# A change to a kernel

A Trainium2 kernel in raw Bass. Each change is traced through the code before it is run; then its result is given, and at the end why.

## The inputs

From the reference program:

~~~python
kernel_name = 'mk_perceiver_d1_seqx_r2_924c67'
~~~

The reference program's inputs, by name, type and shape:

~~~text
x: float32 [16, 128, 512]
ctx_1024: float32 [16, 2048, 512]
L0_xattn_wq: float32 [512, 512]
L0_xattn_bq: float32 [512]
L0_xattn_wk: float32 [512, 512]
L0_xattn_bk: float32 [512]
L0_xattn_wv: float32 [512, 512]
L0_xattn_bv: float32 [512]
L0_xattn_wo: float32 [512, 512]
L0_xattn_bo: float32 [512]
L0_attn_ln1_scale: float32 [512]
L0_attn_ln1_bias: float32 [512]
L0_attn_wq: float32 [512, 16, 32]
L0_attn_wk: float32 [512, 16, 32]
L0_attn_wv: float32 [512, 16, 32]
L0_attn_wo: float32 [16, 32, 512]
L0_attn_ln2_scale: float32 [512]
L0_attn_ln2_bias: float32 [512]
L0_attn_w1: float32 [512, 2048]
L0_attn_b1: float32 [2048]
L0_attn_w2: float32 [2048, 512]
L0_attn_b2: float32 [512]
L0_ffn_w_gate: float32 [1408, 512]
L0_ffn_w_up: float32 [1408, 512]
L0_ffn_w_down: float32 [512, 1408]
~~~

## The kernel

This version passes the check below. Parts that the changes do not touch are left out, as marked.

~~~python
import numpy as np
import concourse.bass as bass
from concourse import mybir
from contextlib import ExitStack
F32 = mybir.dt.float32
F32R = mybir.dt.float32r
ACT = mybir.ActivationFunctionType
ALU = mybir.AluOpType
AX = mybir.AxisListType
P = 128
B, S, D = 16, 128, 512
KEYS = 2048
NH, DH = 16, 32
DC = D // P
HG = P // DH
KC = 512
NKC = KEYS // KC
KT = KEYS // P
TPC = KC // P
MT = 4
START = 1
# ... lines 22 to 40 left out
def looped(nc, eng, start, end):
    return nc.Fori(start, end, engines=[eng.engine], hint_back_edge=True)
# ... lines 43 to 47 left out
def norm_stats(dve, src, st, eps, chain, before, var_ready):
# ... lines 49 to 51 left out
    dve.tensor_reduce(st[:, 6:8], halves[:, 1:3], AX.X, ALU.add).then_inc(chain, 1)
# ... lines 53 to 55 left out
    dve.tensor_scalar(st[:, 7:8], st[:, 7:8], 1.0 / D, eps, ALU.mult, ALU.add).then_inc(chain, 1)
    dve.tensor_scalar(st[:, 10:11], st[:, 10:11], st[:, 10:11], 0.25, ALU.mult, ALU.mult).then_inc(chain, 1)
    dve.wait_ge(chain, before + 6)
    dve.tensor_tensor(st[:, 9:10], st[:, 7:8], st[:, 10:11], ALU.add).then_inc(var_ready, 1)
def q_phase(nc, x, wq, bq, ident, q_all):
    scale = float(DH) ** -0.5
    with ExitStack() as stack:
# ... lines 63 to 84 left out
        x_v = x.rearrange("(m j) p d -> m p j d", j=MT)
        q_v = q_all.rearrange("(m j) g p s -> m g p j s", j=MT)
        NM = B // MT
# ... lines 88 to 136 left out
        def _(dve):
# ... lines 138 to 143 left out
            def normalise(m):
                dve.wait_ge(rstd_ready, START + m + 1)
                dve.wait_ge(turned, START + m * MT)
                for j in range(MT):
                    dve.tensor_scalar(y_t[:, j], x_t[:, j], st[:, j, 8:9], rstd[:, j:j + 1],
                                      ALU.subtract, ALU.mult).then_inc(y_ready, 1)
            def macro(m, last=False):
                for j in range(MT):
                    dve.wait_ge(yT_hi, START + m * MT + (j + 1))
                    hi = yT[0][:, :, j * S:(j + 1) * S]
                    dve.tensor_tensor(yT[1][:, :, j * S:(j + 1) * S], tr[:, j].rearrange("p (c s) -> p c s", c=DC),
                                      hi.bitcast(F32), ALU.subtract).then_inc(yT_ready, 1)
                if not last:
                    stats(m + 1)
                    normalise(m + 1)
            stats(0)
            normalise(0)
            for c in range(DC):
                dve.wait_ge(w_hi, START + c + 1)
                dve.tensor_tensor(w[1][:, c], w_raw[:, c], w[0][:, c].bitcast(F32), ALU.subtract).then_inc(w_ready, 1)
            with looped(nc, dve, 0, NM - 1) as m:
                macro(m)
            macro(NM - 1, last=True)
        @block.tensor
        def _(pe):
            pe.wait_ge(loaded, START + 48)
            with looped(nc, pe, 0, NM) as m:
                for j in range(MT):
                    pe.wait_ge(y_ready, START + m * MT + (j + 1))
                    pe.wait_ge(yT_ready, START + m * MT)
                    for c in range(DC):
                        t = pe.transpose(tr[:, j, c * P:(c + 1) * P], y_t[:, j, c * P:(c + 1) * P], id_t[:])
                    t.then_inc(turned, 1)
                pe.wait_ge(yT_ready, START + m * MT + MT)
                pe.wait_ge(w_ready, START + DC)
                pe.wait_ge(q_ready, START + m * DC)
                for g in range(DC):
                    for c in range(DC):
                        mm = split_matmul(pe, pr[:, g], [k[:, c, g * P:(g + 1) * P] for k in w],
                                          [k[:, c] for k in yT], c == 0, c == DC - 1)
                    mm.then_inc(projected, 1)
def await_count(eng, sem, value):
    if not isinstance(value, int) or value > 0:
        eng.wait_ge(sem, START + value)
def cross_phase(nc, ctx, wk, bk, wv, bv, ident, q_all, attT):
    NS = NKC * DC
    ADDS = NS - DC
    def items(s):
        if s < DC:
            return [("k", 0, s)]
        c, half = divmod(s - DC, DC)
        if half < 2:
            return [("v", c, 2 * half), ("v", c, 2 * half + 1)]
        return [("k", c + 1, 2 * half - 4), ("k", c + 1, 2 * half - 3)]
    with ExitStack() as stack:
        sc = Scope(nc, stack, "x")
        k_t = sc.sb("k", [P, DC, KEYS])
        v_t = sc.sb("v", [P, KT, D])
        wk_t = [sc.sb(f"wk{k}", [P, DC, D], F32R) for k in range(2)]
        wv_t = [sc.sb(f"wv{k}", [P, DC, D], F32R) for k in range(2)]
        ctx_raw = sc.sb("ctx_raw", [P, DC, KC])
        ctx_t = [sc.sb(f"ctx{k}", [P, 2, DC, KC], F32R) for k in range(2)]
        probsT = sc.sb("probsT", [P, 2, HG, TPC, S])
        pairs = sc.sb("pairs", [P, HG, 2, S])
        total = sc.sb("total", [P, DC, HG, S])
        part = sc.sb("part", [P, HG, S])
        q_max = sc.sb("q_max", [P, DC, S])
        q_t = sc.sb("q", [P, DC, S])
        pick = sc.sb("pick", [P, DC, P], F32R)
        recip = sc.sb("recip", [P, D])
        out_t = sc.sb("out", [P, D])
        id_t = sc.sb("id", [P, P])
        shift_in = sc.sb("shift_in", [P, P])
        shift = sc.sb("shift", [P, S], F32R)
        ones = sc.sb("ones", [P, DH])
        one = sc.sb("one", [P, 1, 1])
        maxima = sc.sb("maxima", [P, NKC, NH])
        neg_max = sc.sb("neg_max", [P, NH])
        pick_col = sc.sb("pick_col", [P, DC])
        bk_t, bv_t = sc.sb("bk", [P, DC]), sc.sb("bv", [P, DC])
        scores = sc.ps("scores", [P, HG, KC])
        acc = sc.ps("acc", [P, DC, S])
        proj = sc.ps("proj", [P, 2, KC])
        den = sc.ps("den", [P, DC, S])
        loaded, w_hi, w_ready, set_up = sc.sem("loaded"), sc.sem("w_hi"), sc.sem("w_ready"), sc.sem("set_up")
        picked = sc.sem("picked")
        ctx_loaded, ctx_hi, ctx_ready = sc.sem("ctx_loaded"), sc.sem("ctx_hi"), sc.sem("ctx_ready")
        q_max_loaded, q_loaded = sc.sem("q_max_loaded"), sc.sem("q_loaded")
        k_done, k_ready = sc.sem("k_done"), sc.sem("k_ready")
        v_done, v_ready = sc.sem("v_done"), sc.sem("v_ready")
        m_done, maxed, negated, shift_cols = sc.sem("m_done"), sc.sem("maxed"), sc.sem("negated"), sc.sem("shift_cols")
        turned, shift_ready = sc.sem("turned"), sc.sem("shift_ready")
        scored, exped, pv_done = sc.sem("scored"), sc.sem("exped"), sc.sem("pv_done")
        paired, summed, added, den_done = sc.sem("paired"), sc.sem("summed"), sc.sem("added"), sc.sem("den_done")
        recip_ready, normed, out_ready, stored = (
            sc.sem("recip_ready"), sc.sem("normed"), sc.sem("out_ready"), sc.sem("stored"))
        def rows(j):
# ... lines 241 to 246 stand in the diff
            def load_ctx(n, c):
                await_count(sp, ctx_ready, n * NKC + c)
                sp.dma_start(ctx_raw[:], ctx[n][c]).then_inc(ctx_loaded, 16)
            def load_q_max(n):
                await_count(sp, m_done, n * NS)
                sp.dma_start(q_max[:], q_all[n].rearrange("g p s -> p g s")).then_inc(q_max_loaded, 16)
            def load_q(i):
                await_count(sp, scored, i * NS)
                sp.dma_start(q_t[:], q_all[i].rearrange("g p s -> p g s")).then_inc(q_loaded, 16)
            def store(i):
                sp.wait_ge(out_ready, START + (i + 1))
                sp.dma_start(attT[i], out_t[:]).then_inc(stored, 16)
            def macro(i, ahead=True):
                load_ctx(i + 1, 1)
                load_q_max(i + 1)
                load_ctx(i + 1, 2)
                load_ctx(i + 1, 3)
                if ahead:
                    load_ctx(i + 2, 0)
                load_q(i + 1)
                store(i)
            sp.dma_start(probsT[:, 0].rearrange("p j t s -> p (j t s)"), wk.rearrange("p c n -> p (c n)")).then_inc(loaded, 16)
            load_ctx(0, 0)
            load_q_max(0)
            load_q(0)
            for c in range(1, NKC):
                load_ctx(0, c)
            load_ctx(1, 0)
            with looped(nc, sp, 0, B - 2) as i:
                macro(i)
            macro(B - 2, ahead=False)
            store(B - 1)
            sp.wait_ge(stored, START + 16 * B)
        @block.gpsimd
        def _(pool):
            def split_ctx(n, c):
                pool.wait_ge(ctx_loaded, START + (n * NKC + c + 1) * 16)
                await_count(pool, v_done, n * KT + (c - 1) * TPC)
                pool.tensor_tensor(ctx_t[0][:, c % 2], ctx_raw[:], one[:].to_broadcast([P, DC, KC]),
                                   ALU.mult).then_inc(ctx_hi, 1)
# ... lines 287 to 305 stand in the diff
                pool.tensor_tensor(out_t[:].rearrange("p (g s) -> p g s", g=DC),
# ... lines 307 to 316 stand in the diff
                add_bias(i)
            pool.memset(one[:], 1.0).then_inc(set_up, 1)
            pool.memset(ones[:], 1.0).then_inc(set_up, 1)
            pool.memset(shift_in[:], 0.0).then_inc(set_up, 1)
            pool.wait_ge(set_up, START + 3)
            for c in range(NKC):
                split_ctx(0, c)
            split_ctx(1, 0)
            pool.wait_ge(loaded, START + 16 * 5)
# ... lines 326 to 332 stand in the diff
                if kind == "k":
                    act.wait_ge(k_done, START + n * NS + (c * DC + t + 1))
                    act.activation(k_t[:, t, cols(c, KC)], proj[:, t % 2], ACT.Identity,
                                   bias=bk_t[:, t:t + 1]).then_inc(k_ready, 1)
                else:
                    act.wait_ge(v_done, START + n * KT + (c * TPC + t + 1))
                    act.activation(v_t[:, c * TPC + t, :], proj[:, t % 2], ACT.Copy).then_inc(v_ready, 1)
            def exp(i, s):
                act.wait_ge(scored, START + i * NS + (s + 1))
                act.wait_ge(pv_done, START + i * NS + max(s - 1, 0))
                act.wait_ge(paired, START + i * NS + max(s - 1, 0))
                act.activation(probsT[:, s % 2].rearrange("p j t s -> p (j t s)"),
                               scores[:].rearrange("p j n -> p (j n)"), ACT.Exp).then_inc(exped, 1)
            def copy_shift(n):
# ... lines 347 to 361 stand in the diff
            act.dma_start(id_t[:], ident).then_inc(loaded, 16)
            act.wait_ge(loaded, START + 16 * 5)
            for raw, w in ((probsT[:, 0].rearrange("p j t s -> p (j t s)"), wk_t), (total[:].rearrange("p g j s -> p (g j s)"), wv_t)):
                act.activation(w[0][:].rearrange("p c n -> p (c n)"), raw, ACT.Copy).then_inc(w_hi, 1)
            act.wait_ge(w_ready, START + 2)
# ... lines 367 to 375 stand in the diff
        @block.vector
        def _(dve):
            def maximum(n, m):
                c, g = divmod(m, DC)
                dve.wait_ge(m_done, START + n * NS + (m + 1))
                dve.tensor_reduce(maxima[:, c, cols(g, HG)], scores[:], AX.X, ALU.max).then_inc(maxed, 1)
            def negate(n):
                dve.wait_ge(maxed, START + n * NS + NS)
                dve.tensor_reduce(neg_max[:], maxima[:].rearrange("p c h -> p h c"), AX.X, ALU.max,
                                  negate=True).then_inc(negated, 1)
                dve.wait_ge(negated, START + (n + 1))
                await_count(dve, turned, n)
                by_row = neg_max[:].rearrange("p (g j) -> p j g", g=DC)
                slots = shift_in[:].rearrange("p (j r) -> p j r", r=DH)
                dve.tensor_copy(slots[:, :, 0:2 * DC:2].bitcast(F32R), by_row).then_inc(shift_cols, 1)
                dve.wait_ge(shift_cols, START + 2 * n + 1)
                dve.tensor_tensor(slots[:, :, 1:2 * DC:2], by_row, slots[:, :, 0:2 * DC:2],
                                  ALU.subtract).then_inc(shift_cols, 1)
            def normalise(i):
                dve.wait_ge(den_done, START + (i + 1))
                dve.wait_ge(out_ready, START + i)
                dve.reciprocal(recip[:], den[:].rearrange("p g s -> p (g s)")).then_inc(recip_ready, 1)
# ... lines 398 to 408 stand in the diff
                dve.wait_ge(w_hi, START + k + 1)
                dve.tensor_tensor(w[1][:].rearrange("p c n -> p (c n)"), raw,
                                  w[0][:].rearrange("p c n -> p (c n)").bitcast(F32), ALU.subtract).then_inc(w_ready, 1)
            for g in range(DC):
                dve.tensor_reduce(pick_col[:, g:g + 1], id_t[:].rearrange("p (j r) -> p j r", r=DH)[:, :, 2 * g:2 * g + 2],
                                  AX.XY, ALU.add).then_inc(picked, 1)
                dve.wait_ge(picked, START + 2 * g + 1)
                dve.tensor_copy(pick[:, g], pick_col[:, g:g + 1].to_broadcast([P, P])).then_inc(picked, 1)
            dve.wait_ge(set_up, START + 3)
            for c in range(NKC):
                for g in range(DC):
                    maximum(0, c * DC + g)
# ... lines 421 to 427 stand in the diff
                if kind == "k":
                    if t == 0:
                        pe.wait_ge(ctx_ready, START + n * NKC + (c + 1))
                    if t >= 2:
                        pe.wait_ge(k_ready, START + n * NS + (c * DC + t - 1))
                    else:
                        await_count(pe, v_ready, n * KT + ((c - 1) * TPC + t + 3))
                    for d in range(DC):
                        mm = split_matmul(pe, proj[:, t % 2], [w[:, d, cols(t, P)] for w in wk_t],
                                          [x[:, c % 2, d] for x in ctx_t], d == 0, d == DC - 1)
                    mm.then_inc(k_done, 1)
                else:
                    if t >= 2:
                        pe.wait_ge(v_ready, START + n * KT + (c * TPC + t - 1))
                    else:
                        pe.wait_ge(k_ready, START + n * NS + (c * DC + t + 3))
                    for d in range(DC):
                        mm = split_matmul(pe, proj[:, t % 2], [x[:, c % 2, d, cols(t, P)] for x in ctx_t],
                                          [w[:, d] for w in wv_t], d == 0, d == DC - 1)
                    mm.then_inc(v_done, 1)
            def top(n, m):
                c, g = divmod(m, DC)
                pe.wait_ge(k_ready, START + n * NS + (m + 1))
                if m == 0:
                    pe.wait_ge(q_max_loaded, START + (n + 1) * 16)
                for j in range(HG):
                    mm = pe.matmul(scores[:, j], q_max[rows(j), g], k_t[rows(j), g, cols(c, KC)], start=True, stop=True)
                mm.then_inc(m_done, 1)
            def score(i, s):
                c, g = divmod(s, DC)
                if s == 0:
                    pe.wait_ge(q_loaded, START + (i + 1) * 16)
                    pe.wait_ge(shift_ready, START + (i + 1))
                for j in range(HG):
                    pe.matmul(scores[:, j], pick[rows(j), g],
                              shift[rows(j)].rearrange("p (o s) -> p o s", o=1).to_broadcast([DH, TPC, S]),
                              start=True, stop=False)
                for t in range(TPC):
                    for j in range(HG):
                        mm = pe.matmul(scores[:, j, cols(t, S)], k_t[rows(j), g, cols(c * TPC + t, P)],
                                       q_t[rows(j), g], start=False, stop=t == TPC - 1)
                mm.then_inc(scored, 1)
            def weigh(i, s):
                c, g = divmod(s, DC)
                pe.wait_ge(exped, START + i * NS + (s + 1))
                if s == 0:
                    pe.wait_ge(normed, START + i)
                if g == 0:
                    pe.wait_ge(v_ready, START + i * KT + (c + 1) * TPC)
                for t in range(TPC):
                    for j in range(HG):
                        mm = pe.matmul(acc[rows(j), g], v_t[:, c * TPC + t, cols(g * HG + j, DH)], probsT[:, s % 2, j, t],
                                       start=s == 0 and t == 0, stop=s == NS - 1 and t == TPC - 1)
                mm.then_inc(pv_done, 1)
            def denominators(i):
                pe.wait_ge(added, START + (i + 1) * ADDS)
                pe.wait_ge(recip_ready, START + i)
                for j in range(HG):
                    mm = pe.matmul(den[rows(j)], ones[:], total[:, :, j], start=True, stop=True)
                mm.then_inc(den_done, 1)
            def turn(n):
# ... lines 489 to 494 stand in the diff
                    elif s:
                        pe.wait_ge(exped, START + i * NS + s)
                    score(i, s)
                    if s:
                        weigh(i, s - 1)
                    todo = items(s) if own else []
                    for it in todo[:1]:
                        item(i + 1, *it)
                    if own and s >= DC:
                        pe.wait_ge(exped, START + i * NS + (s + 1))
# ... lines 505 to 521 stand in the diff
            for c in range(NKC):
# ... lines 523 to 532 stand in the diff
PRODUCT_ORDER = (2, 3, 0, 1)
UNROLL = 4
class Tile:
    def __init__(self, n, k):
        self.n, self.k = n, k
    def back(self, d):
        return Tile(self.n + (self.k - d) // UNROLL, (self.k - d) % UNROLL)
    def count(self, per=1, plus=0):
        return self.n * (UNROLL * per) + (self.k * per + plus)
    def ring(self, n):
        return self.k % n
    def exists(self):
        return not isinstance(self.n, int) or 0 <= self.n < B // UNROLL
def pipeline(nc, eng, step, depth):
    for k in range(UNROLL):
        step(Tile(0, k))
    with looped(nc, eng, 1, B // UNROLL) as n:
        for k in range(UNROLL):
            step(Tile(n, k))
    for k in range(depth):
        step(Tile(B // UNROLL, k))
def self_phase(nc, att, x, wo, bo, ln1, w_qkv, wo2, ln2, ident, resid, y2):
    eps_k = 0.001
    with ExitStack() as stack:
        sc = Scope(nc, stack, "s")
        weights = (wo, *w_qkv, wo2)
        w_raw = sc.sb("w_raw", [P, 2, DC, D])
        w_t = [[sc.sb(f"w{n}_{k}", [P, DC, D], F32R) for k in range(2)] for n in range(len(weights))]
        rows = {name: sc.sb(name, [P, D]) for name in ("bo", "s1", "b1", "s2", "b2")}
        id_t = sc.sb("id", [P, P])
        causal = sc.sb("causal", [P, S])
        ones = sc.sb("ones", [P, DH])
        half = sc.sb("half", [P, 1])
        att_t = sc.sb("att", [P, 2, D])
        x_t = sc.sb("x", [P, 2, D])
        xbo = sc.sb("xbo", [P, 2, D])
        attT = [sc.sb(f"attT{k}", [P, D], F32R) for k in range(2)]
        x1 = sc.sb("x1", [P, D])
        u = sc.sb("u", [P, UNROLL, D])
        xu = sc.sb("xu", [P, UNROLL, D])
        yn = sc.sb("yn", [P, D])
        ys = sc.sb("ys", [P, D])
        y = sc.sb("y", [P, 2, D])
        yT = [sc.sb(f"yT{k}", [P, D], F32R) for k in range(2)]
        phi_q, relu_k = sc.sb("phi_q", [P, D]), sc.sb("relu_k", [P, D])
        v_t = sc.sb("v", [P, 2, D])
        qT, kT = sc.sb("qT", [P, D]), sc.sb("kT", [P, D])
        am = sc.sb("am", [P, HG, DC, S])
        rden, an = sc.sb("rden", [P, D]), sc.sb("an", [P, D])
        anT = [sc.sb(f"anT{k}", [P, D], F32R) for k in range(2)]
        xm = sc.sb("xm", [P, D])
        zn, zs = sc.sb("zn", [P, D]), sc.sb("zs", [P, D])
        z_out, r_out = sc.sb("z_out", [P, 2, D]), sc.sb("r_out", [P, 2, D])
        st = sc.sb("st", [P, 3, 12])
        rstd = sc.sb("rstd", [P, 3])
        bank = [sc.ps(f"bank{k}", [P, D]) for k in range(8)]
        wload = [sc.sem(f"wload{k}") for k in range(2)]
        w_hi, w_ready, rows_loaded = sc.sem("w_hi"), sc.sem("w_ready"), sc.sem("rows")
        set_up = sc.sem("set_up")
        att_loaded = [sc.sem(f"att_loaded{k}") for k in range(2)]
        x_loaded = [sc.sem(f"x_loaded{k}") for k in range(2)]
        xbo_ready, attT_hi, attT_lo, m1 = (sc.sem(n) for n in ("xbo_ready", "attT_hi", "attT_lo", "m1"))
        x1_ready, u_ready, xu_ready = sc.sem("x1_ready"), sc.sem("u_ready"), sc.sem("xu_ready")
        linked = [sc.sem(f"linked{k}") for k in range(3)]
        var = [sc.sem(f"var{k}") for k in range(3)]
        rstd_ready = [sc.sem(f"rstd{k}") for k in range(3)]
        yn_ready, ys_ready, y_ready = sc.sem("yn"), sc.sem("ys"), sc.sem("y_ready")
        t2, yT_hi, yT_lo, qkv = sc.sem("t2"), sc.sem("yT_hi"), sc.sem("yT_lo"), sc.sem("qkv")
        q_ready, k_ready, v_ready = sc.sem("q_ready"), sc.sem("k_ready"), sc.sem("v_ready")
        t3, qT_ready, kT_ready = sc.sem("t3"), sc.sem("qT_ready"), sc.sem("kT_ready")
        a_done, am_ready, nd = sc.sem("a_done"), sc.sem("am_ready"), sc.sem("nd")
        rden_ready, an_ready, anT_hi, anT_lo = (sc.sem(n) for n in ("rden", "an_ready", "anT_hi", "anT_lo"))
        m3, xm_ready, r_ready, zn_ready, zs_ready, z_ready = (
            sc.sem(n) for n in ("m3", "xm", "r_ready", "zn", "zs", "z_ready"))
        z_stored = [sc.sem(f"z_stored{k}") for k in range(2)]
        r_stored = [sc.sem(f"r_stored{k}") for k in range(2)]
        att_v, x_v, resid_v, y2_v = (a.rearrange("(n k) s d -> n k s d", k=UNROLL) for a in (att, x, resid, y2))
        def weights_behind(s):
            if isinstance(s.n, int) and s.n == 0 and s.k < 2:
                return ((1, 2, 3), (4,))[s.k]
# ... lines 613 to 615 left out
        def _(sp):
# ... lines 617 to 638 left out
            for k in range(2):
                sp.wait_ge(r_stored[k], START + 8 * B)
                sp.wait_ge(z_stored[k], START + 8 * B)
        @block.gpsimd
        def _(pool):
# ... lines 644 to 653 left out
            def step(s):
                if s.exists():
                    pool.wait_ge(x_loaded[s.ring(2)], START + s.back(s.ring(2)).count(8, 16))
                    await_count(pool, x1_ready, s.count(plus=-1))
                    pool.tensor_tensor(xbo[:, s.ring(2)], x_t[:, s.ring(2)], rows["bo"][:],
                                       ALU.add).then_inc(xbo_ready, 1)
                if s.exists():
                    rsqrt(0, s)
                    pool.wait_ge(u_ready, START + s.count(plus=1))
                    pool.tensor_tensor(xu[:, s.k], x1[:], u[:, s.k], ALU.add).then_inc(xu_ready, 1)
# ... lines 664 to 668 left out
                    pool.tensor_tensor(y[:, s.ring(2)], ys[:], rows["b1"][:], ALU.add).then_inc(y_ready, 1)
                e = s.back(3)
                if e.exists():
# ... lines 672 to 676 left out
                    pool.tensor_tensor(z_out[:, e.ring(2)], zs[:], rows["b2"][:], ALU.add).then_inc(z_ready, 1)
# ... lines 678 to 711 left out
        def _(dve):
# ... lines 713 to 715 left out
            def normalise(k, dst, src, s, done):
                dve.wait_ge(rstd_ready[k], START + s.count(plus=1))
                dve.tensor_scalar(dst, src, st[:, k, 8:9], rstd[:, k:k + 1], ALU.subtract,
                                  ALU.mult).then_inc(done, 1)
# ... lines 720 to 731 left out
            def step(s):
# ... lines 733 to 756 left out
                if s.exists():
# ... lines 758 to 760 left out
                    dve.tensor_tensor(x1[:], bank[2][:], xbo[:, s.ring(2)], ALU.add).then_inc(x1_ready, 1)
                    dve.wait_ge(x1_ready, START + s.count(plus=1))
                    stats(0, x1[:], s)
                    normalise(0, u[:, s.k], x1[:], s, u_ready)
# ... lines 765 to 767 left out
                    normalise(1, yn[:], u[:, s.k], s, yn_ready)
                e = s.back(1)
                if e.exists():
                    dve.wait_ge(qkv, START + e.count(3, 1))
                    dve.tensor_scalar(phi_q[:], bank[0][:], 0.0, eps_k, ALU.max, ALU.add).then_inc(q_ready, 1)
# ... lines 773 to 777 left out
                if e.exists():
                    dve.wait_ge(m3, START + e.count(plus=1))
                    dve.tensor_tensor(xm[:], bank[2][:], u[:, e.k], ALU.add).then_inc(xm_ready, 1)
                    dve.wait_ge(xu_ready, START + e.count(plus=1))
                    await_count(dve, r_stored[e.ring(2)], e.back(e.ring(2)).count(8))
                    dve.tensor_tensor(r_out[:, e.ring(2)], bank[2][:], xu[:, e.k], ALU.add).then_inc(r_ready, 1)
# ... lines 784 to 786 left out
                    normalise(2, zn[:], xm[:], e, zn_ready)
                e = s.back(1)
                if e.exists():
                    dve.wait_ge(t3, START + e.count(2, 2))
                    dve.tensor_scalar(kT[:], bank[6][:], eps_k, None, ALU.add).then_inc(kT_ready, 1)
# ... lines 792 to 795 left out
        def _(pe):
# ... lines 797 to 818 left out
            def step(s):
# ... lines 820 to 843 left out
                if e.exists():
                    pe.wait_ge(anT_hi, START + e.count(plus=1))
                    pe.wait_ge(anT_lo, START + e.count(plus=1))
                    pe.wait_ge(x1_ready, START + (s.count(plus=1) if s.exists() else B))
# ... lines 848 to 883 left out
QPER = QPIECES // (B // MT)
# ... lines 885 to 899 left out
def to_grid(dve, z, mag, chain, before, done):
# ... lines 901 to 905 left out
    dve.scalar_tensor_tensor(out=z, in0=mag, scalar=1.5 * 2.0 ** 22, in1=z, op0=ALU.mult,
                             op1=ALU.add).then_inc(chain, 1)
    dve.wait_ge(chain, before + 3)
    dve.scalar_tensor_tensor(out=z, in0=mag, scalar=-1.5 * 2.0 ** 22, in1=z, op0=ALU.mult,
                             op1=ALU.add).then_inc(done, 1)
# ... lines 911 to 919 left out
def mlp_phase(nc, y2, w1, b1, w2, b2, ident, w_ff, resid, x2, wq_ff):
    with ExitStack() as stack:
# ... lines 922 to 944 left out
        NM = B // MT
# ... lines 946 to 955 left out
        def _(sp):
# ... lines 957 to 960 left out
            def macro(m, first=False, last=False):
                if not first:
                    sp.wait_ge(out_ready, START + m * MT)
                    sp.dma_start(r_t[:], r_v[m]).then_inc(r_loaded, 16)
                    sp.dma_start(x2_v[m - 1], out_t[:]).then_inc(stored, 16)
                for f in range(FT):
                    if first and f + 2 < FT:
                        load_weights(f + 2)
                    if f < QPER:
                        await_count(sp, ff_ready, m * QPER + max(f - 1, 0))
                        sp.dma_start(ff_src[:, f % 2], ff_v[m][f]).then_inc(ff_loaded[f % 2], 16)
                    if f == 1 and not last:
                        sp.wait_ge(turned, START + m * MT + MT)
                        sp.dma_start(y_t[:], y_v[m + 1]).then_inc(y_loaded, 16)
                    if 1 <= f <= QPER:
                        sp.wait_ge(ff_ready, START + m * QPER + f)
                        sp.dma_start(ffq_v[m][f - 1], ff_dst[:, (f - 1) % 2]).then_inc(ff_stored[(f - 1) % 2], 16)
# ... lines 978 to 984 left out
            macro(0, first=True)
            with looped(nc, sp, 1, NM - 1) as m:
                macro(m)
            macro(NM - 1, last=True)
# ... lines 989 to 994 left out
        def _(pool):
# ... lines 996 to 1000 left out
            with looped(nc, pool, 0, NM) as m:
                pool.wait_ge(r_loaded, START + m * 16 + 16)
                for j in range(MT):
                    pool.tensor_tensor(r_t[:, j], r_t[:, j], b2_t[:], ALU.add).then_inc(rb_ready, 1)
        @block.scalar
        def _(act):
# ... lines 1007 to 1014 left out
            def macro(m, first=False, last=False):
                for f in range(FT):
                    if first and 1 <= f < FT - 1:
                        split_weights(f + 1)
                    act.wait_ge(hid_done, START + m * FT + (f + 1))
                    act.wait_ge(h_lo, START + m * FT + max(f - 1, 0))
                    act.activation(hf[:, f % 2], hid[:, f % 2], ACT.Gelu_apprx_tanh,
                                   bias=b1_t[:, f:f + 1]).then_inc(gelu_done, 1)
                    act.wait_ge(gelu_done, START + m * FT + (f + 1))
                    act.activation(hT[0][:, f % 2], hf[:, f % 2], ACT.Copy).then_inc(h_hi, 1)
                if not last:
                    for j in range(MT):
                        input_hi(m + 1, j)
# ... lines 1028 to 1032 left out
            macro(0, first=True)
            with looped(nc, act, 1, NM - 1) as m:
                macro(m)
            macro(NM - 1, last=True)
        @block.vector
        def _(dve):
# ... lines 1039 to 1042 left out
            def macro(m, last=False):
                for f in range(FT):
                    dve.wait_ge(h_hi, START + m * FT + (f + 1))
                    dve.tensor_tensor(hT[1][:, f % 2], hf[:, f % 2], hT[0][:, f % 2].bitcast(F32),
                                      ALU.subtract).then_inc(h_lo, 1)
                    if f < QPER:
                        q = m * QPER + f
                        dve.wait_ge(ff_loaded[f % 2], START + m * 16 * ((QPER + 1 - f % 2) // 2) + 16 * (f // 2 + 1))
                        dve.wait_ge(ff_stored[f % 2], START + m * 16 * ((QPER + 1 - f % 2) // 2) + 16 * (f // 2))
                        quantise(dve, ff_dst[:, f % 2], ff_src[:, f % 2], ff_mag[:], sc4, QW, q_chain,
                                 START + q * QLINKS, rounded, START + q).then_inc(ff_ready, 1)
                if not last:
                    for j in range(MT):
                        input_lo(m + 1, j)
                dve.wait_ge(rb_ready, START + m * MT + MT)
                dve.wait_ge(stored, START + m * 16)
                for j in range(MT):
                    dve.wait_ge(acc_done, START + m * MT + (j + 1))
                    dve.tensor_tensor(out_t[:, j], acc[:, j], r_t[:, j], ALU.add).then_inc(out_ready, 1)
            for j in range(MT):
                input_lo(0, j)
            macro(0)
            with looped(nc, dve, 1, NM - 1) as m:
                macro(m)
            macro(NM - 1, last=True)
        @block.tensor
        def _(pe):
            pe.wait_ge(loaded, START + 48)
            def turn(m, j):
                pe.wait_ge(y_loaded, START + m * 16 + 16)
                pe.wait_ge(yT_lo, START + m * MT + max(j - 1, 0))
                for c in range(DC):
                    mm = pe.transpose(tr[:, j % 2, c * P:(c + 1) * P], y_t[:, j, c * P:(c + 1) * P], id_t[:])
                mm.then_inc(turned, 1)
            def macro(m, first=False, last=False):
                def hidden(f):
                    if first:
                        pe.wait_ge(w_ready, START + 2 * f + 2)
                    pe.wait_ge(gelu_done, START + m * FT + max(f - 1, 0))
                    for c in range(DC):
                        mm = split_matmul(pe, hid[:, f % 2], [w[:, c, f * P:(f + 1) * P] for w in w1_t],
                                          [a[:, c] for a in yT], c == 0, c == DC - 1)
                    mm.then_inc(hid_done, 1)
                def output(f):
                    pe.wait_ge(h_lo, START + m * FT + (f + 1))
                    if f == 0:
                        pe.wait_ge(out_ready, START + m * MT)
                    for j in range(MT):
                        mm = split_matmul(pe, acc[:, j], [a[:, f % 2, j * S:(j + 1) * S] for a in hT],
                                          [w[:, f] for w in w2_t], f == 0, f == FT - 1)
                        if f == FT - 1:
                            mm.then_inc(acc_done, 1)
                pe.wait_ge(yT_lo, START + m * MT + MT)
                hidden(0)
                for f in range(1, FT):
                    hidden(f)
                    if f == FT - 1 and not last:
                        turn(m + 1, 0)
                        turn(m + 1, 1)
                    output(f - 1)
                if not last:
                    turn(m + 1, 2)
                    turn(m + 1, 3)
                output(FT - 1)
            for j in range(MT):
                turn(0, j)
            macro(0, first=True)
            with looped(nc, pe, 1, NM - 1) as m:
                macro(m)
            macro(NM - 1, last=True)
FC = FF // P
CHUNKS = ((0, 512), (512, 512), (1024, 384))
def ffn_phase(nc, x2, wq_ff, ident, out):
    with ExitStack() as stack:
# ... lines 1117 to 1165 left out
        x_v, out_v = (a.rearrange("(n k) s d -> n k s d", k=UNROLL) for a in (x2, out))
# ... lines 1167 to 1171 left out
        def _(sp):
# ... lines 1173 to 1185 left out
            for k in range(2):
                sp.wait_ge(stored[k], START + 8 * B)
# ... lines 1188 to 1246 left out
        def _(dve):
# ... lines 1248 to 1256 left out
            def step(s):
# ... lines 1258 to 1266 left out
                if e3.exists():
                    dve.wait_ge(down, START + e3.count(plus=1))
                    await_count(dve, stored[e3.ring(2)], e3.back(e3.ring(2)).count(8))
                    dve.tensor_tensor(out_t[:, e3.ring(2)], bank[7][:], x_t[:, e3.k], ALU.add)\
# ... lines 1271 to 1349 left out
def build_program(nc, a, out):
    q_all = nc.dram_tensor("q_all", [B, DC, P, S], F32, kind="Internal").ap()
    attT = nc.dram_tensor("attT", [B, P, DC * S], F32, kind="Internal").ap()
    resid, y2, x2 = (nc.dram_tensor(n, [B, S, D], F32, kind="Internal").ap() for n in ("resid", "y2", "x2"))
# ... lines 1354 to 1361 left out
def kernel(x, ctx_1024, L0_xattn_wq, L0_xattn_bq, L0_xattn_wk, L0_xattn_bk, L0_xattn_wv, L0_xattn_bv, L0_xattn_wo,
# ... lines 1363 to 1375 left out
    ctx = np.asarray(ctx_1024).reshape(B, NKC, KC, DC, P).transpose(0, 1, 4, 3, 2)
# ... lines 1377 to 1396 left out
    out = nc.dram_tensor("out", (B, S, D), F32, kind="ExternalOutput").ap()
# ... lines 1398 to 1400 left out
~~~

## The check

Each version is built for the chip and then run in the instruction-level simulator with its race detector on. The run must end, and the outputs must be finite and agree with the reference within bounds. A version can fail by a data race, a semaphore race, a deadlock, NaN or inf, wrong values, a read of memory that it has not written, or a refusal by the build. The simulator fills memory that was never written with NaN and refuses most reads of bytes that still belong to an earlier tile.

## Change 1, to the kernel above

~~~diff
--- before.py
+++ after.py
@@ -241,6 +241,19 @@
             return slice(j * DH, (j + 1) * DH)
         def cols(n, m):
             return slice(n * m, (n + 1) * m)
+        def add_up(eng, i, s):
+            eng.wait_ge(exped, START + i * NS + (s + 1))
+            eng.wait_ge(summed, START + i * NS + s)
+            eng.tensor_tensor(pairs[:], probsT[:, s % 2, :, 0:2], probsT[:, s % 2, :, 2:4], ALU.add).then_inc(paired, 1)
+            eng.wait_ge(paired, START + i * NS + (s + 1))
+            if s < DC:
+                eng.wait_ge(den_done, START + i)
+                eng.tensor_tensor(total[:, s], pairs[:, :, 0], pairs[:, :, 1], ALU.add).then_inc(summed, 1)
+            else:
+                eng.wait_ge(added, START + i * ADDS + (s - DC))
+                eng.tensor_tensor(part[:], pairs[:, :, 0], pairs[:, :, 1], ALU.add).then_inc(summed, 1)
+                eng.wait_ge(summed, START + i * NS + (s + 1))
+                eng.tensor_tensor(total[:, s % DC], total[:, s % DC], part[:], ALU.add).then_inc(added, 1)
         block = sc.block()
         @block.sync
         def _(sp):
@@ -287,19 +300,6 @@
                 pool.wait_ge(ctx_hi, START + n * NKC + (c + 1))
                 pool.tensor_tensor(ctx_t[1][:, c % 2], ctx_raw[:], ctx_t[0][:, c % 2].bitcast(F32),
                                    ALU.subtract).then_inc(ctx_ready, 1)
-            def add_up(i, s):
-                pool.wait_ge(exped, START + i * NS + (s + 1))
-                pool.wait_ge(summed, START + i * NS + s)
-                pool.tensor_tensor(pairs[:], probsT[:, s % 2, :, 0:2], probsT[:, s % 2, :, 2:4], ALU.add).then_inc(paired, 1)
-                pool.wait_ge(paired, START + i * NS + (s + 1))
-                if s < DC:
-                    pool.wait_ge(den_done, START + i)
-                    pool.tensor_tensor(total[:, s], pairs[:, :, 0], pairs[:, :, 1], ALU.add).then_inc(summed, 1)
-                else:
-                    pool.wait_ge(added, START + i * ADDS + (s - DC))
-                    pool.tensor_tensor(part[:], pairs[:, :, 0], pairs[:, :, 1], ALU.add).then_inc(summed, 1)
-                    pool.wait_ge(summed, START + i * NS + (s + 1))
-                    pool.tensor_tensor(total[:, s % DC], total[:, s % DC], part[:], ALU.add).then_inc(added, 1)
             def add_bias(i):
                 pool.wait_ge(normed, START + (i + 1))
                 pool.wait_ge(stored, START + i * 16)
@@ -307,10 +307,10 @@
                                    recip[:].rearrange("p (g s) -> p g s", g=DC),
                                    bv_t[:].rearrange("p (g o) -> p g o", o=1).to_broadcast([P, DC, S]),
                                    ALU.add).then_inc(out_ready, 1)
-            def macro(i, own=True, ahead=True):
+            def macro(i, ahead=True):
                 for s in range(NS):
-                    add_up(i, s)
-                    if own and s in (1, 5, 9):
+                    add_up(pool, i, s)
+                    if s in (1, 5, 9):
                         split_ctx(i + 1, (s + 3) // 4)
                     if ahead and s == 13:
                         split_ctx(i + 2, 0)
@@ -326,7 +326,7 @@
             with looped(nc, pool, 0, B - 2) as i:
                 macro(i)
             macro(B - 2, ahead=False)
-            macro(B - 1, own=False, ahead=False)
+            add_bias(B - 1)
         @block.scalar
         def _(act):
             def item(n, kind, c, t):
@@ -347,15 +347,16 @@
                 act.wait_ge(turned, START + (n + 1))
                 act.activation(shift[:], scores[:, 0, 0:S], ACT.Copy).then_inc(shift_ready, 1)
             def macro(i, own=True):
+                item(i, "v", NKC - 1, TPC - 1)
+                copy_shift(i)
                 for s in range(NS):
                     exp(i, s)
                     if own:
                         for it in items(s):
                             item(i + 1, *it)
                 if own:
-                    for v in range(TPC):
+                    for v in range(TPC - 1):
                         item(i + 1, "v", NKC - 1, v)
-                    copy_shift(i + 1)
             act.dma_start(total[:].rearrange("p g j s -> p (g j s)"), wv.rearrange("p c n -> p (c n)")).then_inc(loaded, 16)
             act.dma_start(bk_t[:], bk).then_inc(loaded, 16)
             act.dma_start(bv_t[:], bv).then_inc(loaded, 16)
@@ -367,9 +368,8 @@
             for c in range(NKC):
                 for g in range(DC):
                     item(0, "k", c, g)
-                for v in range(TPC):
+                for v in range(TPC if c < NKC - 1 else TPC - 1):
                     item(0, "v", c, v)
-            copy_shift(0)
             with looped(nc, act, 0, B - 1) as i:
                 macro(i)
             macro(B - 1, own=False)
@@ -398,11 +398,10 @@
                 dve.wait_ge(recip_ready, START + (i + 1))
                 dve.tensor_tensor(recip[:], acc[:].rearrange("p g s -> p (g s)"), recip[:],
                                   ALU.mult).then_inc(normed, 1)
-            def macro(i, own=True):
-                if own:
-                    for m in range(NS):
-                        maximum(i + 1, m)
-                    negate(i + 1)
+            def macro(i):
+                for m in range(NS):
+                    maximum(i + 1, m)
+                negate(i + 1)
                 normalise(i)
             for k, (raw, w) in enumerate(((probsT[:, 0].rearrange("p j t s -> p (j t s)"), wk_t),
                                           (total[:].rearrange("p g j s -> p (g j s)"), wv_t))):
@@ -421,7 +420,9 @@
             negate(0)
             with looped(nc, dve, 0, B - 1) as i:
                 macro(i)
-            macro(B - 1, own=False)
+            for s in range(NS):
+                add_up(dve, B - 1, s)
+            normalise(B - 1)
         @block.tensor
         def _(pe):
             def item(n, kind, c, t):
@@ -489,6 +490,8 @@
                 pe.wait_ge(shift_cols, START + 2 * n + 2)
                 pe.transpose(scores[:, 0, 0:P], shift_in[:], id_t[:]).then_inc(turned, 1)
             def macro(i, own=True):
+                item(i, "v", NKC - 1, TPC - 1)
+                turn(i)
                 for s in range(NS):
                     if own and s > DC:
                         pe.wait_ge(maxed, START + (i + 1) * NS + (s - DC))
@@ -505,17 +508,15 @@
                         top(i + 1, s - DC)
                     for it in todo[1:]:
                         item(i + 1, *it)
-                weigh(i, NS - 1)
                 if own:
                     for v in range(TPC):
                         m = NS - DC + v
                         pe.wait_ge(maxed, START + (i + 1) * NS + m)
                         top(i + 1, m)
-                        item(i + 1, "v", NKC - 1, v)
-                    denominators(i)
-                    turn(i + 1)
-                else:
-                    denominators(i)
+                        if v < TPC - 1:
+                            item(i + 1, "v", NKC - 1, v)
+                weigh(i, NS - 1)
+                denominators(i)
             pe.wait_ge(w_ready, START + 2)
             pe.wait_ge(picked, START + 2 * DC)
             pe.wait_ge(set_up, START + 3)
@@ -523,10 +524,10 @@
                 for g in range(DC):
                     item(0, "k", c, g)
                 for v in range(TPC):
-                    item(0, "v", c, v)
+                    if c < NKC - 1 or v < TPC - 1:
+                        item(0, "v", c, v)
                     await_count(pe, maxed, c * DC + v)
                     top(0, c * DC + v)
-            turn(0)
             with looped(nc, pe, 0, B - 1) as i:
                 macro(i)
             macro(B - 1, own=False)
~~~

### Trace

1. Hunks in order.
 - `add_up` becomes a shared helper with an `eng` argument; it touches `probsT`, `pairs`, `part`, `total` and the semaphores `paired`, `summed`, `added`.
 - Pool: local `add_up` removed, `own` dropped, and the last macro reduced to `add_bias(B - 1)`.
 - Act: `item(i, "v", 3, 3)` and `copy_shift(i)` move to the head of `macro(i)`; the tail does v tiles 0..2; the prologue loses one v tile and `copy_shift(0)`.
 - Vector: the last trip runs sixteen `add_up(dve, B - 1, s)` and then `normalise(B - 1)`.
 - PE: the fourth v tile and `turn(i)` move to the head of the macro; `weigh(i, NS - 1)` moves from before the tail loop to after it; the prologue drops v tile 15 and `turn(0)`.

2. Does the helper on two engines mix increments? Pool finishes sample 14, leaving `summed` at START+240 and `added` at START+180. DVE's first helper call waits `summed >= START + 15*16`, which needs every Pool sum; Pool's last `paired` precedes its last `summed` by a wait. DVE's first `added` increment follows `wait_ge(added, START + 180)`, so Pool's 180 are complete. `total[:, s]` is rewritten only after `den_done >= START+15`. Sample 15's `exp` needs `paired >= START+240+max(s-1, 0)`, which DVE supplies from s=2 on. The two owners are ordered.

3. Are DVE operands legal? `pairs`, `probsT` slices and `total` are all fp32 SBUF, shape [P, HG, 2, S] or [P, HG, S], starting at partition 0. VectorE takes two SBUF inputs in one quadrant. Legal.

4. Does Pool lose work needed for sample 15? `macro(14, ahead=False)` does `split_ctx(15, 1..3)`, and chunk 0 was split in macro 13 at s=13. `add_bias(15)` waits `normed >= START+16`, after DVE's `normalise(15)`. Nothing is missing.

5. Does delaying v tile 15 stall the context ring? Pool at s=1 of macro i does `split_ctx(i+1, 1)`, waiting `v_done >= START+(i+1)*16`. The sixteenth `v_done` of sample i comes at PE's head of macro i, before score 0. For i=0: the prologue gives 15, the head gives 16, and the wait needs 16. `split_ctx(1, 0)` in the prologue needs 12. Slot 1 still holds chunk 3 until then. It closes.

6. Does the `proj` ring hold? Head tile t=3 waits `v_ready >= START+i*16+14`, so tile 13 (also `proj[:, 1]`) has been copied. Next, `k` t=0 waits `(i+1)*16-1` and t=1 waits `(i+1)*16`; Act supplies the latter at the head of its macro before any exp. Act and PE item orders match: prologue 15 v tiles, head one, then items, tail three.

7. Does the moved turn collide on `scores`? `turn(i)` waits `shift_cols >= START+2i+2`, after `negate(i)`, which waits for all sixteen `maxed`. `copy_shift(i)` reads the bank, and `score(i, 0)` waits `shift_ready >= START+i+1`. `shift` is overwritten only after `turned`, which PE issues after all scores of sample i-1. Tail `top`s wait `maxed`, and `top(i+1, 11)` already waited `exped >= START+i*16+16`. No conflict here, and `turn` has its producers: DVE runs `negate(i+1)` before `normalise(i)`.

8. What did the old position of `weigh(i, NS - 1)` protect? With s=15, c=3, g=3, it reads
 `v_t[:, c * TPC + t, cols(g * HG + j, DH)]`, that is `v_t` tiles 12, 13, 14, 15 of sample i. The tail items write, on Act,
 `act.activation(v_t[:, c * TPC + t, :], proj[:, t % 2], ACT.Copy).then_inc(v_ready, 1)` for tiles 12, 13, 14 of sample i+1. `v_t` has a single copy of KT tiles, without a sample ring. Formerly `weigh(i, 15)` preceded these items on PE, and the Trainium skill's TensorE page says matmuls complete in program order, so `v_done` implied that the reads were over. Now the items come first.

9. Does some wait on Act still hold the write? Act's v item waits only `v_done >= START+(i+1)*16+13`, 14, 15. Before it, `exp(i, 15)` waits `pv_done >= START+i*16+14`, covering weigh 0..13 only. Weigh 14 precedes the items on PE. Nothing covers weigh 15. In the other direction, `weigh(i, 15)` waits `exped >= START+i*16+16`; its `v_ready` wait is only for g==0.

10. Trip i=0 by hand. PE: `top(1,12)`, v item 0, `top(1,13)`, v item 1, `top(1,14)`, v item 2, `top(1,15)`, `weigh(0,15)`. Item 2 waits `v_ready >= START+16+13`: Act has already replaced tile 12, so weigh 15 reads sample 1's tile 12 on every schedule. The interleaved `top` waits on `maxed` concern DVE and not Act, and those on `k_ready` concern only Act's k items, which come before its tail items.

11. Tiles 13 and 14: Act may write tile 13 once `v_done` reaches START+30, tile 14 at START+31. PE goes on to `top(1,15)` and `weigh(0,15)` without waiting for `v_ready` START+30 or START+31. Could a chain through DVE order them? `top(1,15)` waits `maxed >= START+31`, fed by `m_done` and DVE alone; `shift_ready` and `exped` carry nothing later than exp 15 from Act. So Act's writes of tiles 13 and 14 and PE's reads of the same SBUF bytes are unordered. The same holds at i=7 and at i=14; sample 15 has no tail items.

12. Other moves of the same kind: tile 15 of i+1 is written by the head item of macro i+1, whose PE matmul follows `weigh(i, 15)`, so it is safe. Its readers at c=3 wait `v_ready >= START+(i+1)*16+16` at s=12. Could the delayed weigh hang? Act's next `exp(i+1, 0)` needs `pv_done >= START+(i+1)*16`, given by weigh 15, whose own wait is on `exped`; the tail's waits on `maxed`, `k_ready` and `v_ready` ahead of it are met without that exp. Pool's sums need `exped` too. No cycle appears. Lines 489 to 494 and 511 to 521 stand in the diff context.

13. Weighing: two faults share one cause. Stale-by-overwrite tile 12 gives wrong values but is ordered; tiles 13 and 14 are overwritten by Act with no order against the PE reads, from the first loop trip. The race detector meets the unordered pair long before outputs are compared. The forecast is a data race on `v_t`, with wrong values behind it.

Verdict before the run: it fails with a data race (chance of passing: 3 in 100).

### Result

The version failed with a data race.

~~~text
RaceCondition: Single-core race (core 0)
READ(x_v) without proper synchronization with prior op WRITE(x_v) which is Activation instruction #122, but this READ is only synchronized with Activation instructions through #121.
Prior Instruction I-1397 : ACT Activation wait:S[x_v_done]>=R[Activation_tmp_1378] out=[dt.float32@x_v_set+6656:[[8192, 128], [1, 512]]] in=[dt.float32@x_proj_set+512:[[1024, 128], [1, 512]], 0, 1, 0] func=ActivationFunctionType.Copy  update:S[x_v_ready]++1
Current Instruction I-3473 :  PE Matmult out=[dt.float32@x_acc_set+384:[[512, 32], [1, 128]]] in=[dt.float32@x_probsT_set+2176:[[4096, 128], [1, 128]], dt.float32@x_v_set+7040:[[8192, 128], [1, 32]]] start_tensor_calc=False stop_tensor_calc=False tile_size=(128, 32) tile_position=(0, 0) 
~~~

## Why change 1 failed

Another version passed the same check. Against the failing version:

~~~diff
--- before.py
+++ after.py
@@ -347,8 +347,8 @@
                 act.wait_ge(turned, START + (n + 1))
                 act.activation(shift[:], scores[:, 0, 0:S], ACT.Copy).then_inc(shift_ready, 1)
             def macro(i, own=True):
+                copy_shift(i)
                 item(i, "v", NKC - 1, TPC - 1)
-                copy_shift(i)
                 for s in range(NS):
                     exp(i, s)
                     if own:
@@ -443,6 +443,8 @@
                     else:
                         pe.wait_ge(k_ready, START + n * NS + (c * DC + t + 3))
                     for d in range(DC):
+                        if (c, t, d) == (NKC - 1, TPC - 1, DC - 1):
+                            turn(n)
                         mm = split_matmul(pe, proj[:, t % 2], [x[:, c % 2, d, cols(t, P)] for x in ctx_t],
                                           [w[:, d] for w in wv_t], d == 0, d == DC - 1)
                     mm.then_inc(v_done, 1)
@@ -491,7 +493,6 @@
                 pe.transpose(scores[:, 0, 0:P], shift_in[:], id_t[:]).then_inc(turned, 1)
             def macro(i, own=True):
                 item(i, "v", NKC - 1, TPC - 1)
-                turn(i)
                 for s in range(NS):
                     if own and s > DC:
                         pe.wait_ge(maxed, START + (i + 1) * NS + (s - DC))
@@ -508,6 +509,7 @@
                         top(i + 1, s - DC)
                     for it in todo[1:]:
                         item(i + 1, *it)
+                weigh(i, NS - 1)
                 if own:
                     for v in range(TPC):
                         m = NS - DC + v
@@ -515,7 +517,6 @@
                         top(i + 1, m)
                         if v < TPC - 1:
                             item(i + 1, "v", NKC - 1, v)
-                weigh(i, NS - 1)
                 denominators(i)
             pe.wait_ge(w_ready, START + 2)
             pe.wait_ge(picked, START + 2 * DC)
~~~

`weigh(i, NS - 1)` now follows the tail loop. It still reads sample i's tiles 12 to 15 through `v_t[:, c * TPC + t, cols(g * HG + j, DH)]`. The tail items make Act overwrite tiles 12, 13 and 14 with sample i+1, and `v_t` has no second copy.

The message fits. The write at `x_v_set+6656` is 13 * 512, tile 13. The read at +7040 is 384 columns into that tile, which is g=3, j=0. The `probsT` offset 2176 is slot 1, t=1. PE's last `v_ready` wait, in the t=2 item, needs 13 copies of sample i+1, so it covers tile 12 only. That matches "through #121". Tile 13's copy, #122, is unordered with the read. The sample is not printed; i=0 is likely.

The deciding rule is in the code: Act's wait on `v_done` protects the old tile only if the PE matmul that signals it is issued after the last read. The Trainium skill's TensorE page adds that matmuls complete in program order.

The repair puts `weigh(i, NS - 1)` back before the tail loop. `v_done` then implies that the reads are over, which is a cure. Moving `turn` and `copy_shift` has no bearing on this pair.

A chip would be harmed too: by the t=2 wait, tile 12 is already replaced before the late read, on every schedule.

The trace in hindsight. The forecast was right and reached the real cause. Steps 8 and 9 decided it: the single `v_t` copy, the displaced weigh, and `exp(i, 15)` waiting only for `pv_done` 14 of the sample. Step 11 then named tiles 13 and 14 as the unordered ones, and the message reports tile 13. Recounted: START+29 for tile 12 copied, START+30 and START+31 for the next two, 240 and 180 for `summed` and `added`.

Step 10's second fault, tile 12 replaced in order but too early, is absent from the passing version. That version keeps the DVE `add_up`, the late tile 15 and the dropped Pool macro, so its pass supports the closings in steps 2 to 6 in the simulator.

To carry over. When a reader on PE is moved past matmuls whose completion semaphore lets another engine overwrite the reader's buffer, list what each such increment used to imply. Then check that some other wait still holds the overwrite back.
